# A change to a kernel

A Trainium2 kernel in Tile for eight cores. Each change is traced through the code before it is run; then its result is given, and at the end why.

## The kernel

This version passes the check below.

~~~python
import numpy as np
import ml_dtypes
import concourse.bass as bass
from concourse import mybir
F32 = mybir.dt.float32
BF16 = mybir.dt.bfloat16
ALU = mybir.AluOpType
ACTF = mybir.ActivationFunctionType
AX = mybir.AxisListType
G8 = [list(range(8))]
NEG = -100000.0
CAP = 245.0
EPS_LN = 1e-5
EPS_RMS = 1e-6
C_MS, C_TRI, C_VAL = 0, 49, 177
C_N = 178
def input_shard_spec():
    r = ("core_a", "core_b", "hbm")
    return {
        "x": (r, None, None, None),
        "L0_ffn_w13": (r, None, None),
        "L0_ffn_w2": (r, None, None),
        "L0_ffn_norm_w": (r, None),
    }
def _consts():
    c = np.zeros((128, C_N), np.float32)
    valid = np.zeros(128, bool)
    order = np.full(128, -1)
    for b in range(2):
        for t in range(49):
            valid[64 * b + t] = True
            order[64 * b + t] = 49 * b + t
    for b in range(2):
        for a in range(64):
            for k in range(49):
                c[64 * b + a, C_MS + k] = 0.0 if (k <= a or a >= 49) else NEG
    for t1 in range(128):
        for t in range(128):
            if valid[t1] and valid[t] and order[t1] < order[t]:
                c[t1, C_TRI + t] = 1.0
    c[:, C_VAL] = valid
    return c.astype(ml_dtypes.bfloat16)
def _sel():
    c = np.zeros((7, 7, 128), np.float32)
    for jj, j in enumerate([0, 2, 4, 6, 1, 3, 5]):
        for i in range(7):
            for b in range(2):
                c[jj, i, 64 * b + 7 * i + j] = 1.0
    return c.reshape(7, -1).astype(ml_dtypes.bfloat16)
def kernel(tc, ins, outs):
    nc = tc.nc
    out = outs[0]
    cst_d = nc.inline_tensor(_consts(), name="kconsts")
    id_d = nc.inline_tensor(np.eye(128, dtype=np.float32).astype(ml_dtypes.bfloat16), name="kident")
    sel_d = nc.inline_tensor(_sel(), name="ksel")
    rt = np.zeros((8, 8), np.float32)
    for p in range(8):
        rt[p, :p] = 1.0
    rank_d = nc.inline_tensor(rt.astype(ml_dtypes.bfloat16), name="krank")
    ET = mybir.EngineType
    with tc.tile_pool(name="sb", bufs=1) as sb, tc.tile_pool(
        name="ps", bufs=1, space=bass.MemoryType.PSUM
    ) as ps, tc.manual_schedule(engines={ET.PE, ET.DVE, ET.Activation, ET.SP}):
        def bank(i, shape, dt, name):
            return ps.tile(shape, dt, name=name, tag="b%d" % i)
        X = sb.tile([84, 8, 7, 16], BF16, name="X")
        X2 = sb.tile([84, 7, 8, 16], BF16, name="X2")
        cwn = sb.tile([96, 2, 768], BF16, name="cwn")
        identt = sb.tile([128, 128], BF16, name="identt")
        selt = sb.tile([7, 7, 128], BF16, name="selt")
        cst = sb.tile([128, C_N], BF16, name="cst")
        w13n = sb.tile([128, 8, 192], BF16, name="w13n")
        w2n = sb.tile([96, 2, 512], BF16, name="w2n")
        nwn = sb.tile([1, 192], BF16, name="nwn")
        posn = sb.tile([7, 7, 192], BF16, name="posn")
        cbn = sb.tile([1, 192], BF16, name="cbn")
        wq = [sb.tile([97, 2, 768], BF16, name="wq%d" % i) for i in range(3)]
        wo = sb.tile([128, 6, 192], BF16, name="wo")
        bo = sb.tile([1, 192], BF16, name="bo")
        gwn = sb.tile([8, 192], BF16, name="gwn")
        rankrow = sb.tile([1, 8], BF16, name="rankrow")
        def load_w(eng, i, c):
            W = ins["L0_attn_W_" + "QKV"[i]]
            eng.dma_start(
                out=wq[i][0:96, c, :].rearrange("p (h m) -> p h m", h=12),
                in_=W[:, 96 * c:96 * c + 96, :].rearrange("h d m -> d h m"),
            )
        def load_b(eng, i):
            eng.dma_start(
                out=wq[i][96:97, 1, :],
                in_=ins["L0_attn_b_" + "QKV"[i]][:, :].rearrange("(o h) m -> o (h m)", o=1),
            )
        nc.sync.dma_start(
            out=X[:].rearrange("p a b c -> p (a b c)"),
            in_=ins["x"][:, :, :, :].rearrange("b c (i y) w -> (b c i) (y w)", i=14),
        )
        nc.sync.dma_start(out=identt[:], in_=id_d[:, :])
        pv = ins["L0_tok_pos_table"][:, :]
        for jp, (j0, nj) in enumerate(((0, 4), (4, 3))):
            for ip, (i0, ni) in enumerate(((0, 4), (1, 3))):
                src = bass.AP(
                    tensor=pv.tensor,
                    offset=pv.offset + (ip * 4 * 32 + jp * 4) * 192,
                    ap=[[9 * 192, nj], [9 * 32 * 192, ni], [1, 192]],
                )
                (nc.sync, nc.gpsimd)[jp].dma_start(out=posn[j0:j0 + nj, i0:7:2, :], in_=src)
        nc.scalar.dma_start(
            out=cwn[:],
            in_=ins["L0_tok_conv_w"][:, :, :, :].rearrange("(c p) i a b -> p c (i a b)", c=2),
        )
        nc.scalar.preload_act_table(ACTF.Exp)
        nc.scalar.dma_start(out=selt[:].rearrange("a b c -> a (b c)"), in_=sel_d[:, :])
        nc.scalar.dma_start(out=cbn[:], in_=ins["L0_tok_conv_b"][:].unsqueeze(0))
        nc.sync.dma_start(out=nwn[:], in_=ins["L0_ffn_norm_w"][:, :])
        nc.sync.dma_start(
            out=w13n[:], in_=ins["L0_ffn_w13"][0, :, :].rearrange("(p c) d -> p c d", c=8)
        )
        nc.sync.dma_start(
            out=w2n[:], in_=ins["L0_ffn_w2"][0, :, :].rearrange("(c p) h -> p c h", p=96)
        )
        load_w(nc.sync, 0, 0)
        load_w(nc.sync, 0, 1)
        load_w(nc.sync, 1, 0)
        load_w(nc.sync, 1, 1)
        load_b(nc.gpsimd, 0)
        load_b(nc.gpsimd, 1)
        nc.gpsimd.dma_start(out=cst[:], in_=cst_d[:, :])
        load_b(nc.gpsimd, 2)
        nc.gpsimd.dma_start(out=gwn[:], in_=ins["L0_ffn_gate_w"][:, :])
        nc.gpsimd.dma_start(out=bo[:], in_=ins["L0_attn_b_O"][:].unsqueeze(0))
        load_w(nc.sync, 2, 0)
        load_w(nc.sync, 2, 1)
        nc.sync.dma_start(
            out=wo[:],
            in_=ins["L0_attn_W_O"][:, :, :].rearrange("(p two) m d -> (two m) p d", two=2),
        )
        pid = nc.sync.partition_id()
        nc.sync.dma_start(out=rankrow[:], in_=rank_d[bass.ds(pid, 1), :])
        ident = identt[:]
        ones = sb.tile([128, 128], BF16, name="ones")
        mhalf = sb.tile([128, 1], F32, name="mhalf")
        phalf = sb.tile([128, 1], F32, name="phalf")
        pT = [sb.tile([128, 3, 128], BF16, name="pT%d" % i) for i in range(2)]
        xTh = sb.tile([97, 2, 113], BF16, name="xTh")
        xTl = sb.tile([96, 2, 113], BF16, name="xTl")
        identf = sb.tile([128, 128], F32, name="identf")
        identc = identf[:].rearrange("p (b t) -> p b t", b=2)[:, :, 0:49]
        diag = sb.tile([128, 2, 49], F32, name="diag")
        hc = sb.tile([128, 192], F32, name="hc")
        zTf = sb.tile([96, 2, 128], F32, name="zTf")
        zTh = sb.tile([128, 6, 128], BF16, name="zTh")
        zTl = sb.tile([128, 6, 128], BF16, name="zTl")
        Pf = sb.tile([128, 12, 64], F32, name="Pf")
        V = sb.tile([128, 2, 6, 64], F32, name="V")
        act = [sb.tile([128, 4, 128], BF16, name="act%d" % i) for i in range(2)]
        nc.vector.memset(ones[:], 1.0)
        for t in pT:
            nc.vector.memset(t[:], 0.0)
        nc.vector.memset(xTh[:], 0.0)
        nc.vector.memset(xTl[:], 0.0)
        nc.vector.memset(xTh[96:97, :, :], 1.0)
        nc.vector.memset(mhalf[:], -0.5)
        nc.vector.memset(phalf[:], 0.5)
        for t in (Pf, zTh):
            nc.scalar.activation(
                t[:].rearrange("p a b -> p (a b)"), ones[:, 0:1].to_broadcast([128, 768]),
                ACTF.Copy, scale=0.0,
            )
        nc.gpsimd.memset(zTl[:], 0.0)
        nc.gpsimd.memset(zTf[:], 0.0)
        for a in act:
            nc.gpsimd.memset(a[:], 0.0)
        ndum = [0]
        def warm(bk, n, cols=512):
            t = bank(bk, [128, 512], F32, "dm%d" % ndum[0])
            ndum[0] += 1
            for _ in range(n):
                nc.tensor.matmul(
                    t[:, 0:cols], ones[:], ones[:, 0:1].to_broadcast([128, cols]),
                    start=True, stop=True,
                    skip_group_check=True,
                )
        warm(7, 7)
        Xv = X[:].rearrange("p y j x -> p j y x")
        nc.vector.tensor_copy(X2[:], Xv)
        nc.vector.tensor_copy(identf[:], ident)
        xp = bank(2, [128, 7, 84], BF16, "xp")
        for j in range(7):
            nc.tensor.transpose(
                xp[:, j, :], X2[:, j, :, :].rearrange("p y x -> p (y x)"), ident[0:84, 0:84]
            )
        wTs = sb.tile([128, 6, 192], BF16, name="wTs")
        ct = [bank(0, [128, 3, 192], BF16, "cwT0"), bank(1, [128, 3, 192], BF16, "cwT1")]
        for kk in range(6):
            for c in range(2):
                nc.tensor.transpose(
                    ct[kk // 3][:, kk % 3, 96 * c:96 * c + 96],
                    cwn[:, c, 128 * kk:128 * kk + 128],
                    ident[0:96, 0:96],
                )
        for hf, cp in ((0, nc.vector.tensor_copy), (1, nc.scalar.copy)):
            for b in range(2):
                src = xp[:].rearrange("p j (b c i h) -> p b h c i j", b=2, c=3, h=2)[:, b, hf]
                dst = pT[hf][:, :, 64 * b:64 * b + 49].rearrange("p c (i j) -> p c i j", j=7)
                cp(dst, src)
        nc.vector.tensor_copy(wTs[:, 0:3, :], ct[0][:])
        nc.scalar.copy(wTs[:, 3:6, :], ct[1][:])
        nws = sb.tile([96, 2], F32, name="nws")
        mine13 = sb.tile([96, 2, 1024], BF16, name="mine13")
        mine2 = sb.tile([128, 4, 192], BF16, name="mine2")
        every13 = sb.tile([96, 8, 2, 1024], BF16, name="every13")
        every2 = sb.tile([128, 8, 4, 192], BF16, name="every2")
        nwp = bank(7, [96, 2], F32, "nwp")
        for c in range(2):
            nc.tensor.matmul(
                nwp[:, c:c + 1], nwn[0:1, 96 * c:96 * c + 96], ones[0:1, 0:1], start=True, stop=True
            )
        w13T = [bank(5 + c, [96, 8, 128], BF16, "w13T%d" % c) for c in range(2)]
        def tr13(c):
            for k in range(8):
                nc.tensor.transpose(w13T[c][:, k, :], w13n[:, k, 96 * c:96 * c + 96], ident)
        def evac13(c):
            src = w13T[c][:].rearrange("p k (g q) -> p g k q", g=2)
            dst = mine13[:, c, :].rearrange("p (g k q) -> p g k q", g=2, k=8)
            return dst, src
        nc.vector.tensor_copy(nws[:], nwp[:])
        warm(7, 1)
        hp = bank(3, [128, 192], F32, "hp")
        nc.tensor.matmul(hp[:], ones[0:1, :], cbn[:], start=True, stop=False)
        for i in range(7):
            nc.tensor.matmul(hp[:], selt[:, i, :], posn[:, i, :], start=False, stop=False)
        for k in range(6):
            nc.tensor.matmul(
                hp[:], pT[k % 2][:, k // 2, :], wTs[:, k, :], start=False, stop=(k == 5)
            )
        tr13(0)
        tr13(1)
        h = sb.tile([128, 192], F32, name="h")
        st = sb.tile([128, 6], F32, name="st")
        mv = sb.tile([128, 2], F32, name="mv")
        rstd = sb.tile([128, 1], F32, name="rstd")
        nc.vector.bn_stats(st[:], hp[:])
        nc.vector.bn_aggr(mv[:], st[:])
        nc.vector.tensor_scalar_add(rstd[:], mv[:, 1:2], EPS_LN)
        nc.gpsimd.tensor_tensor(rstd[:], rstd[:], mhalf[:], ALU.pow)
        nc.vector.tensor_scalar(hc[:], hp[:], mv[:, 0:1], None, ALU.subtract)
        nc.vector.tensor_scalar(diag[:], identc, rstd[:], None, ALU.mult)
        d13, s13 = evac13(1)
        nc.vector.tensor_scalar_mul(d13, s13, nws[:, 1:2])
        nc.scalar.copy(h[:], hp[:])
        t2 = bank(2, [128, 4, 192], BF16, "w2T")
        for k in range(4):
            for c2 in range(2):
                for c in range(2):
                    nc.tensor.transpose(
                        t2[64 * c2:64 * c2 + 64, k, 96 * c:96 * c + 96],
                        w2n[:, c, 2 * k + c2:512:8], ident[0:96, 0:96],
                    )
        warm(4, 2)
        xTp = bank(7, [96, 2, 98], F32, "xTp")
        for c in range(2):
            nc.tensor.matmul(
                xTp[:, c, :], hc[:, 96 * c:96 * c + 96],
                diag[:].rearrange("p b t -> p (b t)"), start=True, stop=True,
            )
        warm(4, 1)
        nc.scalar.copy(xTh[0:96, :, 0:98], xTp[:])
        nc.scalar.copy(mine2[:], t2[:])
        d13, s13 = evac13(0)
        nc.scalar.mul(d13, s13, nws[:, 0:1])
        nc.vector.tensor_tensor(xTl[:, :, 0:98], xTp[:], xTh[0:96, :, 0:98], ALU.subtract)
        xparts = ((xTh, 0, 96), (xTh, 1, 97), (xTl, 0, 96), (xTl, 1, 96))
        qT = sb.tile([128, 6, 98], F32, name="qT")
        kT = sb.tile([128, 6, 98], F32, name="kT")
        for which, dst, banks in ((0, qT, (0, 1)), (1, kT, (2, 4))):
            ts = [bank(banks[half], [128, 3, 98], F32, "qk%d%d" % (which, half)) for half in range(2)]
            for g in range(2):
                for half in range(2):
                    for p3 in range(3):
                        p = 3 * half + p3
                        for i in (2 * g, 2 * g + 1):
                            xs, c, K = xparts[i]
                            nc.tensor.matmul(
                                ts[half][:, p3, :], wq[which][0:K, c, 128 * p:128 * p + 128],
                                xs[0:K, c, 0:98],
                                start=(i == 0 and p3 == 0), stop=(i == 3), skip_group_check=True,
                            )
            d0, d1 = dst[:, 0:3, :], dst[:, 3:6, :]
            if which == 0:
                nc.vector.tensor_scalar_mul(d0, ts[0][:], 0.125)
                nc.scalar.mul(d1, ts[1][:], 0.125)
            else:
                nc.vector.tensor_copy(d0, ts[0][:])
                nc.scalar.copy(d1, ts[1][:])
        maskS = cst[:, C_MS:C_MS + 49].unsqueeze(1).to_broadcast([128, 6, 49])
        negm = sb.tile([128, 2, 6], BF16, name="negm")
        ssum = sb.tile([128, 6, 2], F32, name="ssum")
        rsum = sb.tile([128, 12], F32, name="rsum")
        sc = [bank(3, [128, 6, 49], F32, "sc0"), bank(7, [128, 6, 49], F32, "sc1")]
        for r in range(2):
            nc.tensor.matmul(sc[r][:], ident, maskS, start=True, stop=False, skip_group_check=True)
        warm(6, 1)
        for p in range(6):
            for r in range(2):
                for b in range(2):
                    nc.tensor.matmul(
                        sc[r][64 * b:64 * b + 49, p, :],
                        qT[64 * r:64 * r + 64, p, 49 * b:49 * b + 49],
                        kT[64 * r:64 * r + 64, p, 49 * b:49 * b + 49],
                        start=False, stop=True, skip_group_check=True,
                    )
        for r in range(2):
            nc.vector.tensor_reduce(negm[:, r, :], sc[r][:], axis=AX.X, op=ALU.max, negate=True)
        vb = [bank(b, [128, 6, 64], F32, "v%d" % b) for b in range(2)]
        wv = [wq[2][:, c, :].rearrange("k (p r m) -> k p r m", p=6, r=2) for c in range(2)]
        def vmm(b, i):
            xs, c, K = xparts[i]
            for r in range(2):
                nc.tensor.matmul(
                    vb[b][64 * r:64 * r + 64, :, :], xs[0:K, c, 49 * b:49 * b + 64],
                    wv[c][0:K, :, r, :], start=(i == 0), stop=(i == 3), skip_group_check=True,
                )
        Pv = Pf[:].rearrange("q (p r) k -> q p r k", r=2)
        def fold(r):
            nc.tensor.matmul(
                sc[r][:], ident, negm[:, r, :].unsqueeze(2).to_broadcast([128, 6, 49]),
                start=False, stop=True, skip_group_check=True,
            )
        vmm(0, 0)
        vmm(0, 1)
        fold(0)
        nc.scalar.activation(Pv[:, :, 0, 0:49], sc[0][:], ACTF.Exp)
        vmm(0, 2)
        fold(1)
        nc.scalar.activation(Pv[:, :, 1, 0:49], sc[1][:], ACTF.Exp)
        vmm(0, 3)
        nc.scalar.copy(V[:, 0], vb[0][:])
        for i in range(4):
            vmm(1, i)
        nc.scalar.copy(V[:, 1], vb[1][:])
        at = bank(0, [128, 192], F32, "at")
        nc.tensor.matmul(
            at[:], ones[0:1, :], bo[:], start=True, stop=False, skip_group_check=True
        )
        nc.tensor.matmul(
            at[:], identf[:], h[:], start=False, stop=False, skip_group_check=True
        )
        nc.vector.tensor_reduce(ssum[:, :, 0], Pv[:, :, 0, 0:49], axis=AX.X, op=ALU.add)
        nc.vector.tensor_reduce(ssum[:, :, 1], Pv[:, :, 1, 0:49], axis=AX.X, op=ALU.add)
        nc.vector.reciprocal(rsum[:], ssum[:].rearrange("q p r -> q (p r)"))
        PTp = [bank(2, [128, 3, 128], F32, "PTp0"), bank(4, [128, 3, 128], F32, "PTp1")]
        PT = sb.tile([128, 6, 2, 49], F32, name="PT")
        for j in range(3):
            nc.vector.tensor_tensor(
                Pf[:, 4 * j:4 * j + 4, 0:49], Pf[:, 4 * j:4 * j + 4, 0:49],
                rsum[:, 4 * j:4 * j + 4].unsqueeze(2).to_broadcast([128, 4, 49]), ALU.mult,
            )
            for p in (2 * j, 2 * j + 1):
                nc.tensor.transpose(
                    PTp[p // 3][:, p % 3, :],
                    Pf[:, 2 * p:2 * p + 2, :].rearrange("q a k -> q (a k)"), identf[:],
                )
        for hf, cp in ((0, nc.scalar.copy), (1, nc.vector.tensor_copy)):
            cp(
                PT[:, 3 * hf:3 * hf + 3],
                PTp[hf][:].rearrange("k p (b t) -> k p b t", b=2)[:, :, :, 0:49],
            )
        with tc.collective(
            replica_groups=G8, shared_outs=[every13[:], every2[:]], sems=2, stream="w"
        ) as cc:
            cc.remote_dma_broadcast_einops(
                every13[:].rearrange("p r c h -> p r (c h)"),
                mine13[:].rearrange("p c h -> p (c h)"),
                remote_sem=cc.sems[0], repeat="R p f -> S p R f",
            )
            cc.remote_dma_broadcast_einops(
                every2[:].rearrange("p r c h -> p r (c h)"),
                mine2[:].rearrange("p c h -> p (c h)"),
                remote_sem=cc.sems[1], repeat="R p f -> S p R f",
            )
            cc.wait_inc(cc.sems[0], 16, acquire=[every13[:]])
            cc.wait_inc(cc.sems[1], 16, acquire=[every2[:]])
        zq = [
            [bank(((6, 5), (3, 7))[hf][b], [128, 3, 49], F32, "zq%d%d" % (hf, b)) for b in range(2)]
            for hf in range(2)
        ]
        def zmm(hf, r, b, p3):
            p = 3 * hf + p3
            nc.tensor.matmul(
                zq[hf][b][64 * r:64 * r + 64, p3, :],
                V[64 * r:64 * r + 49, b, p, :], PT[64 * r:64 * r + 49, p, b, :],
                start=(p3 == 0), stop=True, skip_group_check=True,
            )
        for hf in range(2):
            for p3 in range(3):
                zmm(hf, 0, 0, p3)
                zmm(hf, 1, 1, p3)
            for p3 in range(3):
                zmm(hf, 1, 0, p3)
                zmm(hf, 0, 1, p3)
        for hf in range(2):
            for b in range(2):
                zh = zTh[:, 3 * hf:3 * hf + 3, 64 * b:64 * b + 49]
                zl = zTl[:, 3 * hf:3 * hf + 3, 64 * b:64 * b + 49]
                nc.scalar.copy(zh, zq[hf][b][:])
                nc.vector.tensor_tensor(zl, zq[hf][b][:], zh, ALU.subtract)
        for hf in range(2):
            for zz in (zTh, zTl):
                for p in range(3 * hf, 3 * hf + 3):
                    nc.tensor.matmul(
                        at[:], zz[:, p, :], wo[:, p, :], start=False,
                        stop=(zz is zTl and p == 5), skip_group_check=True,
                    )
        gwp = bank(4, [96, 2, 8], BF16, "gwp")
        gwT = sb.tile([96, 2, 8], F32, name="gwT")
        for c in range(2):
            nc.tensor.transpose(gwp[:, c, :], gwn[:, 96 * c:96 * c + 96], ident[0:8, 0:8])
        nc.scalar.preload_act_table(ACTF.Silu)
        warm(2, 6)
        h2 = sb.tile([128, 192], F32, name="h2")
        st2 = sb.tile([128, 6], F32, name="st2")
        mv2 = sb.tile([128, 2], F32, name="mv2")
        va = sb.tile([128, 1], F32, name="va")
        s2 = sb.tile([128, 1], F32, name="s2")
        ve2 = sb.tile([128, 1], F32, name="ve2")
        rve = sb.tile([128, 1], F32, name="rve")
        q2 = sb.tile([128, 1], F32, name="q2")
        invr = sb.tile([128, 1], F32, name="invr")
        zTb = sb.tile([96, 2, 98], BF16, name="zTb")
        nc.vector.bn_stats(st2[:], at[:])
        nc.vector.bn_aggr(mv2[:], st2[:])
        nc.vector.tensor_scalar(
            va[:], mv2[:, 1:2], 1.0 + EPS_RMS / 4, EPS_RMS / 4 * EPS_LN, ALU.mult, ALU.add
        )
        nc.gpsimd.tensor_tensor(s2[:], va[:], mhalf[:], ALU.pow)
        hc2 = sb.tile([128, 192], F32, name="hc2")
        diag2 = sb.tile([128, 2, 49], F32, name="diag2")
        nc.vector.tensor_scalar(hc2[:], at[:], mv2[:, 0:1], None, ALU.subtract)
        nc.vector.tensor_scalar(diag2[:], identc, s2[:], None, ALU.mult)
        nc.scalar.copy(h2[:], at[:])
        nc.scalar.copy(gwT[:], gwp[:])
        nc.vector.tensor_scalar_add(ve2[:], mv2[:, 1:2], EPS_LN)
        nc.vector.reciprocal(rve[:], ve2[:])
        nc.vector.tensor_mul(q2[:], va[:], rve[:])
        nc.gpsimd.tensor_tensor(invr[:], q2[:], phalf[:], ALU.pow)
        z2p = [bank((1, 3)[c], [96, 98], F32, "z2p%d" % c) for c in range(2)]
        for c in range(2):
            nc.tensor.matmul(
                z2p[c][:], hc2[:, 96 * c:96 * c + 96],
                diag2[:].rearrange("p b t -> p (b t)"), start=True, stop=True,
            )
        warm(2, 1)
        nc.vector.tensor_copy(zTb[:, 0, :], z2p[0][:])
        nc.scalar.copy(zTb[:, 1, :], z2p[1][:])
        zTfv = zTf[:].rearrange("p c (b t) -> p c b t", b=2)[:, :, :, 0:49]
        nc.vector.tensor_copy(zTfv[:, 0], z2p[0][:].rearrange("p (b t) -> p b t", b=2))
        nc.scalar.copy(zTfv[:, 1], z2p[1][:].rearrange("p (b t) -> p b t", b=2))
        lg = bank(7, [128, 8], F32, "lg")
        l = sb.tile([128, 8], F32, name="l")
        mx = sb.tile([128, 8], F32, name="mx")
        sel = sb.tile([128, 8], BF16, name="sel")
        cnt = sb.tile([1, 8], BF16, name="cnt")
        cnts = sb.tile([1, 8, 8], BF16, name="cnts")
        nb = sb.tile([128, 1], F32, name="nb")
        th = sb.tile([128, 8], F32, name="th")
        wgt = sb.tile([128, 8], F32, name="wgt")
        lower = sb.tile([1, 8, 128], BF16, name="lower")
        cw = sb.tile([128, 8], F32, name="cw")
        cs = sb.tile([128, 1], F32, name="cs")
        cz = sb.tile([128, 1], F32, name="cz")
        acc = sb.tile([128, 192], F32, name="acc")
        fin = sb.tile([128, 192], BF16, name="fin")
        sgs = [sb.tile([128, 4, 98], BF16, name="sg%d" % i) for i in range(2)]
        g, u, y = {}, {}, {}
        def gmm(e):
            g[e] = bank((2, 3)[e % 2], [128, 4, 98], F32, "g%d" % e)
            gu(e, g[e], 0)
        def umm(e):
            u[e] = bank((4, 5)[e % 2], [128, 4, 98], F32, "u%d" % e)
            gu(e, u[e], 512)
        def gu(e, dst, h0):
            for k in range(4):
                for c in range(2):
                    nc.tensor.matmul(
                        dst[:, k, :], every13[:, e, c, h0 + 128 * k:h0 + 128 * k + 128],
                        zTb[:, c, :], start=(c == 0), stop=(c == 1),
                    )
        def ymm(e, ks=range(4)):
            if 0 in ks:
                y[e] = bank((6, 0, 1, 7)[e % 4], [128, 192], F32, "y%d" % e)
            for k in ks:
                nc.tensor.matmul(
                    y[e][:], act[e % 2][:, k, :], every2[:, e, k, :], start=(k == 0), stop=(k == 3)
                )
        def silu(e):
            nc.scalar.activation(sgs[e % 2][:], g[e][:], ACTF.Silu)
        def mul(e, k0=0, k1=4):
            nc.vector.tensor_mul(
                act[e % 2][:].rearrange("p k (b t) -> p k b t", b=2)[:, k0:k1, :, 0:49],
                sgs[e % 2][:].rearrange("p k (b t) -> p k b t", b=2)[:, k0:k1],
                u[e][:].rearrange("p k (b t) -> p k b t", b=2)[:, k0:k1],
            )
        def comb(e):
            nc.vector.scalar_tensor_tensor(
                (fin if e == 7 else acc)[:], y[e][:], cw[:, e:e + 1], acc[:], ALU.mult, ALU.add
            )
        gmm(0)
        nc.vector.tensor_copy(lower[:], rankrow[:].unsqueeze(2).to_broadcast([1, 8, 128]))
        for c in range(2):
            nc.tensor.matmul(lg[:], zTf[:, c, :], gwT[:, c, :], start=(c == 0), stop=(c == 1))
        silu(0)
        umm(0)
        nc.vector.max(mx[:], lg[:])
        nc.vector.tensor_scalar(sel[:], lg[:], mx[:, 1:2], None, ALU.is_ge)
        cntp = bank(6, [1, 8], F32, "cntp")
        nc.tensor.matmul(cntp[:], cst[:, C_VAL:C_VAL + 1], sel[:], start=True, stop=True)
        nc.vector.tensor_copy(cnt[:], cntp[:])
        with tc.collective(replica_groups=G8, shared_outs=[cnts[:]], sems=1, stream="c") as cc:
            cc.remote_dma_broadcast_einops(
                cnts[:], cnt[:], remote_sem=cc.sems[0], repeat="R p f -> S p R f"
            )
            cc.wait_inc(cc.sems[0], 16, acquire=[cnts[:]])
        mul(0)
        gmm(1)
        silu(1)
        umm(1)
        nc.vector.tensor_scalar_mul(l[:], lg[:], invr[:])
        nc.vector.tensor_scalar(nb[:], mx[:, 0:1], mx[:, 1:2], -0.5, ALU.add, ALU.mult)
        nc.vector.tensor_mul(nb[:], nb[:], invr[:])
        nc.scalar.activation(th[:], l[:], ACTF.Tanh, bias=nb[:])
        ymm(0)
        mul(1)
        gmm(2)
        silu(2)
        umm(2)
        nc.vector.tensor_scalar(wgt[:], th[:], 0.5, 0.5, ALU.mult, ALU.add)
        nc.vector.tensor_mul(wgt[:], wgt[:], sel[:])
        ymm(1)
        mul(2)
        gmm(3)
        silu(3)
        umm(3)
        posp = bank(7, [128, 8], F32, "posp")
        nc.tensor.matmul(posp[:], cst[:, C_TRI:C_TRI + 128], sel[:], start=True, stop=False)
        for r in range(8):
            nc.tensor.matmul(
                posp[:], lower[:, r, :], cnts[:, r, :], start=False, stop=(r == 7)
            )
        ymm(2)
        mul(3)
        nc.vector.scalar_tensor_tensor(
            cw[:], posp[:], CAP - 0.5, wgt[:], ALU.is_lt, ALU.mult
        )
        nc.vector.reduce_sum(cs[:], cw[:], axis=AX.X)
        nc.vector.scalar_tensor_tensor(cz[:], cs[:], invr[:], s2[:], ALU.mult, ALU.mult)
        nc.vector.scalar_tensor_tensor(acc[:], hc2[:], cz[:], h2[:], ALU.mult, ALU.add)
        comb(0)
        gmm(4)
        silu(4)
        umm(4)
        ymm(3)
        mul(4)
        comb(1)
        comb(2)
        for e in range(5, 7):
            gmm(e)
            silu(e)
            umm(e)
            ymm(e - 1)
            mul(e)
            comb(e - 2)
        gmm(7)
        silu(7)
        umm(7)
        ymm(6)
        mul(7, 0, 2)
        ymm(7, (0, 1))
        mul(7, 2, 4)
        ymm(7, (2, 3))
        comb(5)
        comb(6)
        comb(7)
        fall = sb.tile([128, 8, 192], BF16, name="fall")
        with tc.collective(replica_groups=G8, shared_outs=[fall[:]], sems=1, stream="f") as cc:
            cc.remote_dma_broadcast_einops(
                fall[:], fin[:], remote_sem=cc.sems[0], repeat="R p f -> S p R f"
            )
            cc.wait_inc(cc.sems[0], 16, acquire=[fall[:]])
        ov = out[:, :, :].rearrange("(r b) t d -> b t r d", b=2)
        nc.sync.dma_start(out=ov[0], in_=fall[0:49, :, :])
        nc.scalar.dma_start(out=ov[1], in_=fall[64:113, :, :])
~~~

## The check

Each version is built for the chip and then run in the instruction-level simulator with its race detector on. The run must end, and the outputs must be finite and agree with the reference within bounds. A version can fail by a data race, a semaphore race, a deadlock, NaN or inf, wrong values, a read of memory that it has not written, or a refusal by the build. The simulator fills memory that was never written with NaN and refuses most reads of bytes that still belong to an earlier tile. Tile gives a tile its slot at its first write; tiles of one tag take their slots in the order in which the code first writes them, while other ready work may be reordered; a deadlock over slots is found when the kernel is built. The race detector takes semaphore waits and drains, with what follows from them, as order. Queue order serves between TensorE's matmuls and transposes, except in the row-tile case below; on another engine it does not order a compute instruction's write after an earlier compute instruction's read, whatever the distance. It also counts as data races, when nothing orders them, two engines on one PSUM bank and 32-partition quadrant, reads included; two matmuls from different row tiles of one tiling mode into one bank and quadrant; and two Pool instructions in which different Q7 cores both read or both write the same 16 partitions, the cores being counted from each operand's start partition. A wait on an engine's compute instruction covers its earlier compute instructions. Most reads of SBUF or PSUM bytes last written under another tensor's name are refused, padding included.

## Change 1, to the kernel above

~~~diff
--- before.py
+++ after.py
@@ -2,6 +2,11 @@
 import ml_dtypes
 import concourse.bass as bass
 from concourse import mybir
+from concourse.libnrt import (
+    PhysicalAddress,
+    get_dma_mask_from_physical,
+    logical_to_physical_core_id,
+)
 F32 = mybir.dt.float32
 BF16 = mybir.dt.bfloat16
 ALU = mybir.AluOpType
@@ -47,6 +52,11 @@
             for b in range(2):
                 c[jj, i, 64 * b + 7 * i + j] = 1.0
     return c.reshape(7, -1).astype(ml_dtypes.bfloat16)
+def _route(first, rank, parity):
+    src = logical_to_physical_core_id(first + rank, parity, trn_type="TRN2")
+    dst = logical_to_physical_core_id(first, parity, trn_type="TRN2")
+    mask = get_dma_mask_from_physical(src, dst)
+    return dst, [e for e in range(16) if mask >> e & 1]
 def kernel(tc, ins, outs):
     nc = tc.nc
     out = outs[0]
@@ -580,12 +590,27 @@
         comb(5)
         comb(6)
         comb(7)
-        fall = sb.tile([128, 8, 192], BF16, name="fall")
-        with tc.collective(replica_groups=G8, shared_outs=[fall[:]], sems=1, stream="f") as cc:
-            cc.remote_dma_broadcast_einops(
-                fall[:], fin[:], remote_sem=cc.sems[0], repeat="R p f -> S p R f"
-            )
-            cc.wait_inc(cc.sems[0], 16, acquire=[fall[:]])
-        ov = out[:, :, :].rearrange("(r b) t d -> b t r d", b=2)
-        nc.sync.dma_start(out=ov[0], in_=fall[0:49, :, :])
-        nc.scalar.dma_start(out=ov[1], in_=fall[64:113, :, :])
+        obuf = nc.dram_tensor("obuf", [784, 192], BF16)
+        with tc.collective(replica_groups=G8, shared_outs=[obuf[:, :]], sems=1, stream="f") as cc:
+            for arm in tc.SwitchCoreId([ET.Pool], n=256):
+                rank = arm.logical % 8
+                first = arm.logical - rank
+                parity = arm.node_id_4 & 1
+                dst, engs = _route(first, rank, parity)
+                half = len(engs) // 2
+                pa = PhysicalAddress.from_phys(dst)
+                for b in range(2):
+                    row = 98 * rank + 49 * b
+                    cc.remote_dma(
+                        obuf[row:row + 49, :], fin[64 * b:64 * b + 49, :],
+                        remote_sem=cc.sems[0], pid=pa.pnc, routing_id=pa.rid,
+                        dma_engine_mask=sum(1 << e for e in engs[half * b:half * b + half]),
+                    )
+                if rank == 0:
+                    total = sum(2 * (len(_route(first, r, parity)[1]) // 2) for r in range(8))
+                    cc.wait_inc(cc.sems[0], total, acquire=[obuf[:, :]])
+        with tc.If(pid == 0):
+            nc.sync.dma_start(
+                out=out[:, :, :].rearrange("b t d -> (b t d)").rearrange("(p f) -> p f", p=112),
+                in_=obuf[:, :].rearrange("a d -> (a d)").rearrange("(p f) -> p f", p=112),
+            )
~~~

### Trace

1. Hunks in order.
 - Imports: three routing helpers from `concourse.libnrt`. No buffer is touched.
 - `_route(first, rank, parity)`: pure Python at build time. It returns the physical destination (logical core `first`) and the list of DMA engines whose bits are set in a mask.
 - Tail: SBUF tile `fall` [128, 8, 192] BF16 goes. DRAM tensor `obuf` [784, 192] BF16 comes. The broadcast and its wait for 16 go. Per-core arms on Pool come, each with two `remote_dma` calls, and only the rank 0 arm waits. The two output DMAs (SP and Activation queues) become one SP DMA under `tc.If(pid == 0)`. No PSUM bank or PSUM tag changes.

2. Names and space. `ET` is bound at the top of `kernel`, and `pid` by `pid = nc.sync.partition_id()` on SP. `fin` is still written by `comb(7)`. `ov` and `fall` have no remaining readers. Removing `fall` frees 8*192*2 = 3072 bytes per partition, so SBUF use shrinks.

3. Which rows of `obuf` are written? `row = 98 * rank + 49 * b`.
 - rank 0: b=0 gives 0..48, b=1 gives 49..97.
 - rank 3: 294..342 and 343..391.
 - rank 7: 686..734 and 735..783.
 The union is 0..783, each row once, so no two senders overlap and no row is left out. The shape 784 is exactly 16*49, and an access out of bounds is excluded.

4. Is the row order that of the output? The old code wrote `out` as `"(r b) t d -> b t r d"`, that is batch 2r+b, token t. Flattened, this is row (2r+b)*49+t = 98r+49b+t, which equals `row` plus t. Source partitions are `fin[64 * b:64 * b + 49, :]`: 0..48 and 64..112, the same as the removed `fall[0:49]` and `fall[64:113]`. The values line up.

5. Final copy shape. 784*192 = 150528 elements, and 150528/112 = 1344. Both sides are rearranged to [112, 1344] in flat order. `fall` went into `out` without a cast on SP, so `out` has the dtype of `fall`, BF16, and `obuf` is BF16 too. No cast is asked of an HWDGE queue. Each row is 2688 contiguous bytes, far below the descriptor limit.

6. Do the waits count what is posted? Let L be the number of engines in a sender's mask and half = L//2. The two calls take `engs[0:half]` and `engs[half:2*half]`, which are disjoint. The expected total is the sum over r of `2 * (len(...) // 2)`.
 - With L=16: half 8, 8+8 = 16 from that sender.
 - With L=4: half 2, 2+2 = 4.
 - With odd L=5: half 2, 2+2 = 4, and the last engine is left unused on both sides of the sum.
 The Trainium skill says that each participating engine's last descriptor makes a strongly ordered +1 to the semaphore. One increment per masked engine therefore matches the total. The old wait of 16 for eight senders at two each also fits an increment counted per engine.
 An empty half would need L below 2. The helper's body is not printed, so L is not known.

7. Can the wait pass early? Sixteen DMAs share `cc.sems[0]`, and intermediate values say nothing about which bytes landed, as the Trainium skill's DMA page warns for transfers sharing a semaphore. The wait here is for the full sum of all sixteen, after which no increment remains. It cannot be met while any share is outstanding. A single threshold is waited on in the executed arm, so a semaphore race does not arise from the count.

8. Do all cores agree on the destination? `first = arm.logical - rank` gives logical 0 for logicals 0..7, and 8 for 8..15. Sender and receiver call `_route` with the same `first` and `parity`, provided all eight sit on one node. For logical 5: rank 5, first 0, destination core 0. For rank 0, source and destination coincide, a loopback through the same call. The rank 0 arm's sum includes its own share. No core other than the first waits for the gather's data, so the waits for that data form no cycle among cores.

9. Is `fin` ready when Pool issues? `comb(7)` writes all of `fin` on DVE, and the DMA names `fin` as its source, so Tile supplies the semaphore. The engine for the arms is `[ET.Pool]`, which is outside `manual_schedule`'s set. Earlier Pool work (memsets, pow, the first two collectives) does not depend on the final gather. Nothing overwrites `fin` afterwards.

10. Is the SP read ordered after the remote writes? `cc.wait_inc(cc.sems[0], total, acquire=[obuf[:, :]])` marks `obuf` as acquired on core 0, and the SP DMA reads `obuf` after it. On cores 1..7 `obuf` is not locally written or acquired, but the read is under `tc.If(pid == 0)` and does not execute there. So no unwritten DRAM is read. `pid` indexes an eight-row table as `rank_d[bass.ds(pid, 1), :]`, so it runs 0..7 and `pid == 0` coincides with rank 0.

11. Is HBM a legal destination? The source is SBUF, the destination is DRAM, and the issuer is Pool, with no PSUM and no transpose. The Trainium skill speaks of remote DMAs into HBM. Whether this builder call accepts a DRAM `shared_outs` is not decided by a printed line.

12. Neighbours. The condition's register lives on SP, and the only instruction in the block is an SP DMA, so no other engine needs the value. The removed Activation DMA leaves nothing waiting on it.

13. What of `out` on cores 1..7? It is no longer written there, whereas before every core wrote its own copy. If the check reads every core's `out`, those seven would be unwritten, NaN. The printed `input_shard_spec` covers inputs only, and no line says which core's output is compared. The guard on core 0 fits a check that takes one core's copy, and the printed lines give no contrary requirement.

14. Weighing. Row coverage, order, shapes and increment total close by arithmetic. The riskiest new access is the SP read of `obuf`, closed by `cc.wait_inc(cc.sems[0], total, acquire=[obuf[:, :]])`. Remaining doubt sits in unprinted matters: output on the other cores first, then builder acceptance of the arms and the DRAM target. The forecast is a pass with moderate confidence.

Verdict before the run: it passes the check (chance of passing: 62 in 100).

### Result

The version passed the check.

## Why change 1 passed

A near version deadlocked:

~~~text
concourse.bass_interp.DeadlockException: Deadlock detected!
 Core 0 deadlocked waiting for Sem104 (collective_3_88), sem=96 is_ge 128 in instruction I-3919
 Core 0 deadlocked waiting for Sem97 (barrier_Pool_Activation_PE_DVE_SP_release), sem=0 is_ge 1 in instruction I-2592
~~~

From that version to this one:

~~~diff
--- before.py
+++ after.py
@@ -53,4 +53,9 @@
                 c[jj, i, 64 * b + 7 * i + j] = 1.0
     return c.reshape(7, -1).astype(ml_dtypes.bfloat16)
+def _route(first, rank, parity):
+    src = logical_to_physical_core_id(first + rank, parity, trn_type="TRN2")
+    dst = logical_to_physical_core_id(first, parity, trn_type="TRN2")
+    mask = get_dma_mask_from_physical(src, dst)
+    return dst, [e for e in range(16) if mask >> e & 1]
 def kernel(tc, ins, outs):
     nc = tc.nc
@@ -590,9 +595,7 @@
             for arm in tc.SwitchCoreId([ET.Pool], n=256):
                 rank = arm.logical % 8
-                dst = logical_to_physical_core_id(
-                    arm.logical - rank, arm.node_id_4 & 1, trn_type="TRN2"
-                )
-                mask = get_dma_mask_from_physical(arm.pa.phys, dst)
-                engs = [e for e in range(16) if mask >> e & 1]
+                first = arm.logical - rank
+                parity = arm.node_id_4 & 1
+                dst, engs = _route(first, rank, parity)
                 half = len(engs) // 2
                 pa = PhysicalAddress.from_phys(dst)
@@ -605,5 +608,6 @@
                     )
                 if rank == 0:
-                    cc.wait_inc(cc.sems[0], 8 * 2 * half, acquire=[obuf[:, :]])
+                    total = sum(2 * (len(_route(first, r, parity)[1]) // 2) for r in range(8))
+                    cc.wait_inc(cc.sems[0], total, acquire=[obuf[:, :]])
         with tc.If(pid == 0):
             nc.sync.dma_start(
~~~

The easiest place to break was the count that guards the read of `obuf`. Each sender posts one increment per engine in its two masks, 2 * (len(engs) // 2) in all, and that number depends on its route to the destination.

The near version announced `8 * 2 * half`, with `half` taken from the rank 0 arm alone. Its message, `sem=96 is_ge 128`, gives half = 8, so the rank 0 mask names 16 engines. If all eight senders had 16, the total would be 128, but only 96 arrived. Rank 0's own 16 leaves 80 from the other seven, so some routes use fewer engines. How the 80 splits is not printed. The barrier wait, `sem=0 is_ge 1`, likely only follows from the first wait.

The passing line is `total = sum(2 * (len(_route(first, r, parity)[1]) // 2) for r in range(8))`. `_route` serves both the masks that are sent and the sum that is announced, so odd masks and shorter routes agree by construction.

By the settled rule, `cc.wait_inc` as called here only declares the count. Core 0's SP read of `obuf` after the join waits for the largest count over the arms, here the full sum, so no increment remains outstanding when it reads. The rules come from the settled facts, the code and the message.

On a chip. No chip run of this version is shown, and a pass in the simulator leaves that open.

The trace in hindsight. Step 6 decided it: it matched the announced sum to each sender's engines without assuming equal masks, as the near run's 96 against 128 demands.

Step 7 is false in "waited on in the executed arm": `wait_inc` executes nothing there. The SP read after the join waits, for the largest count over the arms. Step 1's "only the rank 0 arm waits" has the same fault: that arm only declares. The conclusion of step 7 stands.

Step 6 left L open because the helper is unprinted. Step 11 left open whether the builder takes a DRAM `shared_outs`, and step 13 whether an output written on core 0 alone suffices. The pass settles the last two for this check. The row and shape numbers of steps 3 to 5 recount correctly.

To carry over. When a broadcast is replaced by remote DMAs with per-route engine masks, sum the announced semaphore count over each sender's own mask rather than multiplying one core's mask by the number of senders.
